# A change to a kernel

A Trainium2 kernel in raw Bass for eight cores. Each change is traced through the code before it is run; then its result is given, and at the end why.

## The inputs

From the reference program:

~~~python
kernel_name = 'mk_prb_d1_jaxref_2048_498bf7'
def setup_inputs(seed: int = 0):
    np.random.seed(seed)
    _w = jnp.asarray
    def _L0_attn_setup():
        import jax, jax.numpy as jnp
        import numpy as np
        H = 16
        KVH = 4
        G = H // KVH
        HD = 128
        D = 2048
        BASE = 10000.0
        def _rope(x, cos, sin):
            half = HD // 2
            x1, x2 = (x[..., :half], x[..., half:])
            return jnp.concatenate([x1 * cos - x2 * sin, x1 * sin + x2 * cos], axis=-1)
        key = jax.random.key(seed)
        ks = jax.random.split(key, 5)
        B, S = (2, 2048)
        x = jax.random.normal(ks[0], (B, S, D), dtype=jnp.float32)
        Wq = jax.random.normal(ks[1], (D, H * HD), dtype=jnp.float32) * 0.02
        Wk = jax.random.normal(ks[2], (D, KVH * HD), dtype=jnp.float32) * 0.02
        Wv = jax.random.normal(ks[3], (D, KVH * HD), dtype=jnp.float32) * 0.02
        Wo = jax.random.normal(ks[4], (H * HD, D), dtype=jnp.float32) * 0.02
        return {'x': x, 'Wq': Wq, 'Wk': Wk, 'Wv': Wv, 'Wo': Wo}
    _L0_attn_in = _L0_attn_setup()
    def _L0_ffn_setup():
        import jax, jax.numpy as jnp
        import numpy as np
        HIDDEN = 2048
        INTER = 8192
        MOE_INTER = 1024
        N_ROUTED = 8
        NUM_LOCAL = 8
        TOP_K = 2
        B, S = (4, 2048)
        def _mlp(x, gw, uw, dw):
            g = x @ gw.T
            u = x @ uw.T
            return g * jax.nn.sigmoid(g) * u @ dw.T
        key = jax.random.key(seed)
        ks = jax.random.split(key, 8)
        std = 0.02
        return {'hidden_states': jax.random.normal(ks[0], (B, S, HIDDEN), jnp.float32), 'router_weight': jax.random.normal(ks[1], (N_ROUTED, HIDDEN), jnp.float32) * std, 'sh_gate': jax.random.normal(ks[2], (INTER, HIDDEN), jnp.float32) * std, 'sh_up': jax.random.normal(ks[3], (INTER, HIDDEN), jnp.float32) * std, 'sh_down': jax.random.normal(ks[4], (HIDDEN, INTER), jnp.float32) * std, 'r_gate': jax.random.normal(ks[5], (MOE_INTER, HIDDEN), jnp.float32) * std, 'r_up': jax.random.normal(ks[6], (MOE_INTER, HIDDEN), jnp.float32) * std, 'r_down': jax.random.normal(ks[7], (HIDDEN, MOE_INTER), jnp.float32) * std}
    _L0_ffn_in = _L0_ffn_setup()
    _d = {
        "L0_attn_x": _L0_attn_in["x"],
        "L0_attn_Wq": _L0_attn_in["Wq"],
        "L0_attn_Wk": _L0_attn_in["Wk"],
        "L0_attn_Wv": _L0_attn_in["Wv"],
        "L0_attn_Wo": _L0_attn_in["Wo"],
        "L0_ffn_router_weight": _L0_ffn_in["router_weight"],
        "L0_ffn_sh_gate": _L0_ffn_in["sh_gate"],
        "L0_ffn_sh_up": _L0_ffn_in["sh_up"],
        "L0_ffn_sh_down": _L0_ffn_in["sh_down"],
        "L0_ffn_r_gate": _L0_ffn_in["r_gate"],
        "L0_ffn_r_up": _L0_ffn_in["r_up"],
        "L0_ffn_r_down": _L0_ffn_in["r_down"],
    }
    _x0 = _d["L0_attn_x"]
    _d["L0_attn_x"] = jax.random.normal(jax.random.fold_in(jax.random.key(seed), 1), (2, 8192, 2048), dtype=_x0.dtype)
    del _x0
    return _d
~~~

## The kernel

This version passes the check below. Parts that the changes do not touch are left out, as marked.

~~~python
import math
import numpy as np
import ml_dtypes
import concourse.bass as bass
import concourse.mybir as mybir
from concourse.bass_utils import run_bass_kernel_spmd
from concourse.alu_op_type import AluOpType
from contextlib import ExitStack
F32 = mybir.dt.float32
BF16 = mybir.dt.bfloat16
AF = mybir.ActivationFunctionType
AX = mybir.AxisListType.X
MUL, ADD, SUB = AluOpType.mult, AluOpType.add, AluOpType.subtract
EQ = AluOpType.is_equal
S = 8192
D = 2048
NO = S // 4
NCH = D // 128
NG = S // 512
NB = NO // 512
NSH, NRT = 64, 8
NK = NSH + NRT
NDC = NK + 16
PIECES = ((0, 32), (32, 64), (64, NDC))
NP = NK * NB
GU = 32 * NP
DOWN = 16 * NDC
QUADS = NDC // 8
NSLOTS = 15
FREE = 7
SCALE = 1.0 / math.sqrt(128.0)
ESHIFT = -20.0
def view(ap, extra, dims):
    return bass.AP(ap.tensor, ap.offset + extra,
                   [list(ap.ap[0])] + [list(d) for d in dims])
def attention_steps():
    out = []
    for blk in range(NB):
        for h in range(16):
            for kg in range(4 * blk + 4):
                for half in range(2):
                    out.append((16 * blk + h, blk, h, kg, half, max(-1, kg - 4 * blk)))
    return out
def build():
    nc = bass.Bass("TRN2", target_bir_lowering=False)
    def dram(name, shape, dt, kind):
        return nc.dram_tensor(name, shape, dt, kind=kind).ap()
    xb = dram("xb", [S, D], F32, "ExternalInput")
# ... lines 49 to 51 left out
    wq = dram("wq", [16, 128, D], F32, "ExternalInput")
    wgu = dram("wgu", [NK, 128, 2 * D], F32, "ExternalInput")
    wdo = dram("wdo", [16, 128, NDC * 128], F32, "ExternalInput")
    rw = dram("rw", [128, NCH * 8], F32, "ExternalInput")
    tabk = dram("tabk", [NG, 128, 1024], F32, "ExternalInput")
    tabq = dram("tabq", [NB, 128, 1024], F32, "ExternalInput")
    maskt = dram("maskt", [128, 512], BF16, "ExternalInput")
    ident = dram("ident", [128, 128], BF16, "ExternalInput")
    yt = dram("yt", [D, NO], F32, "ExternalOutput")
    wdo_b = dram("wdo_b", [16, 128, NDC * 128], BF16, "Internal")
    kv_d = dram("kv_d", [4, 128, NG, 1024], BF16, "Internal")
    q_d = dram("q_d", [NB * 16, 128, 512], BF16, "Internal")
    xn_d = dram("xn_d", [NB, 128, NCH, 512], BF16, "Internal")
    act_d = dram("act_d", [NB, 128, NDC, 512], BF16, "Internal")
    steps = attention_steps()
    NS = len(steps)
    NU = 16 * NB
    first = [s == 0 or steps[s - 1][0] != steps[s][0] for s in range(NS)]
    last = [s == NS - 1 or steps[s + 1][0] != steps[s][0] for s in range(NS)]
    end_of = [s for s in range(NS) if last[s]]
    RATE = (GU + NB * DOWN) * 0.88 / NS
    NSLOT = NS + 2
    spos = [int((s + 1) * RATE) for s in range(NSLOT + 2)]
    masks_to = []
    for s in range(NS):
        masks_to.append((masks_to[-1] if s else 0) + (steps[s][5] >= 0))
    NRING, NKVR, NQR = 4, 6, 3
    def gate_end(n):
        return 32 * n + 16
    def up_end(n):
        return 32 * n + 32
    def down_end(j):
        return GU + NDC * (j + 1)
    def tile_end(w):
        if w < NK:
            return up_end(NB * w + NB - 1)
        j, p = divmod(w - NK, 3)
        return down_end(j) - NDC + PIECES[p][1]
    NTILES = NK + 48 * NB
    def products(j, i):
        blk, d = divmod(j, 16)
        if d < 15:
            return (45 + QUADS) * blk + 3 * d + 1 + [q for q in range(3) if PIECES[q][0] <= i][-1]
        return (45 + QUADS) * blk + 46 + i // 8
    def tile_used(e, w):
        if w < NK:
            e.wait_ge(s_u, NB * (w + 1))
        else:
            j, p = divmod(w - NK, 3)
            e.wait_ge(s_dn, products(j, PIECES[p][1] - 1))
    with ExitStack() as top:
        def sem(name):
            return top.enter_context(nc.semaphore(name))
        def sems(name, n):
            return [sem(f"{name}{i}") for i in range(n)]
        s_const, s_msk = sem("ident_in"), sem("mask_in")
        s_set = sem("const_set")
        s_wk, s_wv = sems("wk_in", 4), sems("wv_in", 4)
        s_prep = sems("prep", 4)
        s_x = sems("x_in", 5)
        s_st, s_ag, s_sq = sem("ln_stats"), sem("ln_aggr"), sem("ln_sqrt")
        s_rc, s_nb, s_norm = sem("ln_rcp"), sem("ln_bias"), sem("ln_norm")
        s_xt, s_xev = sem("xt_done"), sem("xt_evac")
        s_tab = sems("tab_in", 2)
        s_k, s_v = sem("k_mm"), sem("v_mm")
        s_r1, s_rope, s_vc = sem("rope_parts"), sem("rope_done"), sem("v_copy")
        s_kvst = sems("kv_store", 2)
        s_xnst = sems("xn_store", 2)
        s_xq = sems("xq_in", NB)
        s_wq = sems("wq_in", 2)
        s_tq = sems("tabq_in", NB)
        s_q, s_qr1, s_qrope = sem("q_mm"), sem("qrope_parts"), sem("qrope_done")
        s_qst = sems("q_store", 3)
        s_rwi, s_rwc = sem("rw_in"), sem("rw_cast")
        s_rt, s_rs, s_re = sem("router_mm"), sem("router_step"), sem("router_exp")
        s_cw, s_dg = sem("comb_weight"), sem("comb_diag")
        s_cbm, s_cb = sem("comb_mm"), sem("comb_done")
        s_wg, s_wd = sems("gate_up_in", NRING), sems("down_in", NRING)
        s_u, s_dn = sem("up_mm"), sem("products_mm")
        s_kv = sems("kvc_in", NKVR)
        s_qi = sems("q_in", NQR)
        s_s, s_exp, s_mk, s_sum = sem("score_mm"), sem("exp_done"), sem("masked"), sem("summed")
        s_pv, s_f, s_hi, s_hl = sem("pv_mm"), sem("folded"), sem("sum_hi"), sem("sum_hilo")
        s_l, s_ri, s_nm = sem("rowsum_mm"), sem("rowsum_rcp"), sem("attn_norm")
        s_ast = sems("attn_store", 2)
        s_aost = sems("act_store", NB)
        s_in = sems("chunks_in", NSLOTS)
# ... lines 139 to 143 left out
        two = top.enter_context(nc.psum_tensor("bank01", [128, 1024], F32)).ap()
        b32 = [two[:, 0:512], two[:, 512:1024]]
        b32 += [top.enter_context(nc.psum_tensor(f"bank{i}", [128, 512], F32)).ap()
# ... lines 147 to 154 left out
        def put(name, cols, dt, at=None):
            size = cols * (4 if dt is F32 else 2)
            where = cursor[0] if at is None else at[0]
            where = (where + 31) // 32 * 32
            assert where + size <= 229344, (name, where + size)
            if at is None:
                cursor[0] = where + size
            else:
                at[0] = where + size
            return nc.alloc_sbuf_tensor_at(name, [128, cols], dt, offset=where).ap()
        idb = put("idb", 128, BF16)
        ones_b = put("ones_b", 128, BF16)
        ones_f = put("ones_f", 128, F32)
        msk = put("msk", 512, BF16)
        c_shift = put("c_shift", 1, F32)
        c_eps = put("c_eps", 1, F32)
        comb = put("comb", 4 * NB, F32)
        combB = [put(f"combB{i}", 512, F32) for i in range(NB)]
        ring_at = [cursor[0]]
        ring = [put(f"ring{i}", 4096, BF16) for i in range(NRING)]
        tab_at = [cursor[0]]
        kvr = [put(f"kvr{i}", 1024, BF16) for i in range(NKVR)]
        qt = [put(f"qt{i}", 512, BF16) for i in range(NQR)]
        tokens = cursor[0]
        xn = [put(f"xn{i}", NCH * 512, BF16) for i in range(NB)]
        shared = cursor[0]
        wkb = put("wkb", NCH * 512, BF16, ring_at)
        wvb = put("wvb", NCH * 512, BF16, ring_at)
        at0 = [tokens]
        xbuf = [put(f"xbuf{i}", D, F32, at0) for i in range(5)]
        xnt = [put(f"xnt{i}", D, BF16, at0) for i in range(4)]
        assert at0[0] <= shared
        tab = [put(f"tab{i}", 1024, F32, tab_at) for i in range(2)]
        at1 = [shared]
        xnfm = [put(f"xnfm{i}", NCH * 512, BF16, at1) for i in range(2)]
        kvt = [put(f"kvt{i}", 4096, BF16, at1) for i in range(2)]
        t1 = put("t1", 512, F32, at1)
        t2 = put("t2", 512, F32, at1)
        stt = [put(f"stt{i}", 24, F32, at1) for i in range(4)]
        mvb = [put(f"mvb{i}", 2, F32, at1) for i in range(4)]
        rstd = [put(f"rstd{i}", 1, F32, at1) for i in range(4)]
        nbias = [put(f"nbias{i}", 1, F32, at1) for i in range(4)]
        wqt = [put(f"wqt{i}", D, BF16, at1) for i in range(2)]
        tq = [put(f"tq{i}", 1024, F32, at1) for i in range(NB)]
        qst = [put(f"qst{i}", 512, BF16, at1) for i in range(3)]
        rwf = put("rwf", NCH * 8, F32, at1)
        rwb = put("rwb", NCH * 8, BF16, at1)
        lgs = put("lgs", 32, F32, at1)
        eqv = put("eqv", 32, F32, at1)
# ... lines 204 to 227 left out
        def pair(ap, a):
            c0 = 128 * max(a, 0)
            return view(ap, c0, [(512, 2), (1, 512 - c0)])
        def stage2_done(e):
            e.wait_ge(s_qrope, 16 * NB)
            e.wait_ge(s_cb, NB)
            for i in range(3):
                e.wait_ge(s_qst[i], 16 * len(range(i, 16 * NB, 3)))
        block = top.enter_context(nc.Block())
        @block.gpsimd
        def _(e):
            for t in range(4):
                e.wait_ge(s_x[t], 16)
                e.dma_start(out=wkb[:, D * t:D * t + D], in_=wk[t]).then_inc(s_wk[t], 16)
            for t in range(4):
                e.dma_start(out=wvb[:, D * t:D * t + D],
                            in_=wv[:, D * t:D * t + D]).then_inc(s_wv[t], 16)
            def load_tile(w):
                if w >= NRING:
                    tile_used(e, w - NRING)
                e.dma_start(out=ring[w % NRING][:, :], in_=wgu[w]).then_inc(s_wg[w % NRING], 16)
            for h in range(16):
                if h >= 2:
                    e.wait_ge(s_q, NB * (h - 1))
                else:
                    e.wait_ge(s_norm, 4 * NG - 8)
                e.dma_start(out=wqt[h % 2][:, :], in_=wq[h]).then_inc(s_wq[h % 2], 16)
                if h in (3, 6, 9, 12):
                    load_tile(h // 3 - 1)
            for w in range(4, NK):
                load_tile(w)
                i = w - 4
                if i < 48:
                    d, (lo_c, hi_c) = i // 3, PIECES[i % 3]
                    if i >= 4:
                        e.wait_ge(s_prep[i % 4], 16 * (i // 4))
                    e.dma_start(out=wdo_b[d][:, lo_c * 128:hi_c * 128],
                                in_=wdo[d][:, lo_c * 128:hi_c * 128]
                                ).then_inc(s_prep[i % 4], 16)
        @block.sync
        def _(e):
            def load_x(n):
                if n < 4 * NG:
                    if n >= 5:
                        e.wait_ge(s_norm, n - 4)
                    e.dma_start(out=xbuf[n % 5][:, :],
                                in_=xb[n * 128:(n + 1) * 128, :]).then_inc(s_x[n % 5], 16)
            def load_tab(g):
                if g < NG:
                    if g >= 2:
                        e.wait_ge(s_rope, 4 * (g - 1))
                    e.dma_start(out=tab[g % 2][:, :], in_=tabk[g]).then_inc(s_tab[g % 2], 16)
            load_x(0)
            e.dma_start(out=idb[:, :], in_=ident).then_inc(s_const, 16)
            for n in range(1, 5):
                load_x(n)
            load_tab(0)
            for n in range(5, 12):
                load_x(n)
            def load_own_tokens():
                e.wait_ge(s_norm, 4 * NG)
                e.wait_ge(s_xnst[0], 16 * (NG // 2))
                e.wait_ge(s_xnst[1], 16 * (NG // 2))
                for blk in range(NB):
                    if blk == 2:
                        e.wait_ge(s_xt, 4 * NG)
                    e.dma_start(out=xn[blk][:, :],
                                in_=xn_d[blk].rearrange("p c t -> p (c t)")).then_inc(s_xq[blk], 16)
                for blk in range(NB):
                    e.dma_start(out=tq[blk][:, :], in_=tabq[blk]).then_inc(s_tq[blk], 16)
            for g in range(NG):
                load_tab(g + 1)
                e.wait_ge(s_xev, 4 * g + 1)
# ... lines 301 to 303 left out
                for n in range(4 * g + 12, 4 * g + 16):
                    load_x(n)
                if g == NG - 1:
                    load_own_tokens()
                e.wait_ge(s_rope, 4 * (g + 1))
# ... lines 309 to 312 left out
            def load_kv(c):
                _, _, h, kg, _, _ = steps[2 * c]
                if c >= NKVR:
                    e.wait_ge(s_pv, 2 * (c - NKVR) + 2)
                e.dma_start(out=kvr[c % NKVR][:, :],
                            in_=kv_d[h // 4][:, kg, :]).then_inc(s_kv[c % NKVR], 16)
            def load_q(u):
                if u >= NQR:
                    e.wait_ge(s_s, end_of[u - NQR] + 1)
                e.dma_start(out=qt[u % NQR][:, :], in_=q_d[u]).then_inc(s_qi[u % NQR], 16)
            e.dma_start(out=rwf[:, :], in_=rw).then_inc(s_rwi, 16)
            e.dma_start(out=msk[:, :], in_=maskt).then_inc(s_msk, 16)
            e.wait_ge(s_kvst[0], 16 * (NG // 2))
            e.wait_ge(s_kvst[1], 16 * (NG // 2))
            for c in range(NKVR):
                load_kv(c)
            for n in range(16 * NB):
                h, blk = n // NB, n % NB
                e.wait_ge(s_qrope, n + 1)
                e.dma_start(out=q_d[16 * blk + h], in_=qst[n % 3][:, :]).then_inc(s_qst[n % 3], 16)
                if n >= 20 and n % 4 == 0 and n // 4 - 5 < NQR:
                    u = n // 4 - 5
                    e.wait_ge(s_qst[NB * u % 3], 16 * (NB * u // 3 + 1))
                    load_q(u)
            todo = []
            for w in range(NK, NTILES):
                todo.append((tile_end(w - NRING), "w", w))
            chunk_steps = [s for s in range(NS) if steps[s][4] == 0]
            for c in range(NKVR, NS // 2):
                todo.append((spos[chunk_steps[c - NKVR] + 2] + 1, "kv", c))
            for u in range(NQR, NU):
                todo.append((spos[end_of[u - NQR]] + 1, "q", u))
            for u in range(NU):
                todo.append((spos[end_of[u] + 3] + 4, "ast", u))
            for n in range(NP):
                todo.append((up_end(n) + 8, "ao", n))
            for i in range(QUADS * NB):
                blk, q = i // QUADS, i % QUADS
                if 8 * q < NK:
                    ready = up_end(NB * (8 * q + 7) + blk) + 40
                else:
                    ready = spos[end_of[16 * blk + 8 * (q - NK // 8) + 7] + 3] + 30
                if i < FREE:
                    free = 0
                elif i < NSLOTS:
                    free = up_end(NP - NB + (i - FREE) // 2)
                else:
                    old = i - NSLOTS
                    free = down_end(16 * (old // QUADS) + 15) - NDC + 8 * (old % QUADS) + 8
                todo.append((max(ready, free), "chunks", i))
            for j in range(16 * NB):
                todo.append((down_end(j - 3) + 3 if j >= 3 else GU + 10, "xr", j))
                todo.append((down_end(j) + 4, "y", j))
            stage2_done(e)
            for _, kind, i in sorted(todo):
                if kind == "w":
                    j, p = divmod(i - NK, 3)
                    d, (lo_c, hi_c) = j % 16, PIECES[p]
                    tile_used(e, i - NRING)
                    if j < 16:
                        t = i - NK
                        e.wait_ge(s_prep[t % 4], 16 * (t // 4 + 1))
                    e.dma_start(out=ring[i % NRING][:, 0:(hi_c - lo_c) * 128],
                                in_=wdo_b[d][:, lo_c * 128:hi_c * 128]
                                ).then_inc(s_wd[i % NRING], 16)
                elif kind == "kv":
                    load_kv(i)
                elif kind == "q":
                    load_q(i)
                elif kind == "ast":
                    e.wait_ge(s_nm, i + 1)
                    e.dma_start(out=act_d[i // 16][:, NK + i % 16, :],
                                in_=ast[i % 2][:, :]).then_inc(s_ast[i % 2], 16)
                elif kind == "ao":
# ... lines 387 to 390 left out
                elif kind == "chunks":
                    blk, q = i // QUADS, i % QUADS
                    if 8 * q < NK:
                        e.wait_ge(s_aost[blk], 16 * (8 * q + 8))
                    else:
                        done = 16 * blk + 8 * (q - NK // 8) + 8
                        e.wait_ge(s_ast[0], 8 * done)
                        e.wait_ge(s_ast[1], 8 * done)
                    if FREE <= i < NSLOTS:
                        e.wait_ge(s_u, NP - NB + (i - FREE) // 2 + 1)
                    elif i >= NSLOTS:
                        old, q8 = divmod(i - NSLOTS, QUADS)
                        e.wait_ge(s_dn, products(16 * old + 15, 8 * q8 + 7))
                    e.dma_start(out=slots[i % NSLOTS][:, :],
                                in_=act_d[blk][:, 8 * q:8 * q + 8, :].rearrange("p c t -> p (c t)")
                                ).then_inc(s_in[i % NSLOTS], 16)
                elif kind == "xr":
                    blk, d = i // 16, i % 16
                    if i == 0:
                        for b in range(NB):
                            e.wait_ge(s_aost[b], 16 * NK)
                    if i >= 3:
                        e.wait_ge(s_ev, i - 2)
                    e.dma_start(out=xr[i % 3][:, :],
                                in_=xot[d * 128:(d + 1) * 128, blk * 512:(blk + 1) * 512]
                                ).then_inc(s_xr[i % 3], 16)
                else:
                    blk, d = i // 16, i % 16
                    e.wait_ge(s_ev, i + 1)
                    e.dma_start(out=yt[d * 128:(d + 1) * 128, blk * 512:(blk + 1) * 512],
                                in_=outb[i % 3][:, :]).then_inc(s_y[i % 3], 16)
            for i in range(3):
                e.wait_ge(s_y[i], 16 * len(range(i, 16 * NB, 3)))
        @block.tensor
        def _(e):
            def transposes(n):
                e.wait_ge(s_norm, n + 1)
                if n >= 2:
                    e.wait_ge(s_xev, n - 1)
                for c in range(NCH):
                    tr = e.transpose(ptx[n % 2][c // 8][:, 128 * (c % 8):128 * (c % 8) + 128],
                                     xnt[n % 4][:, 128 * c:128 * c + 128], idb[:, :])
                tr.then_inc(s_xt, 1)
            e.wait_ge(s_const, 16)
            for n in range(4):
                transposes(n)
            def keys(i):
                g, t = i // 4, i % 4
                if t == 0:
                    e.wait_ge(s_xev, 4 * (g + 1))
                if g == 0:
                    e.wait_ge(s_wk[t], 16)
                if i >= 2:
                    e.wait_ge(s_rope, i - 1)
                for c in range(NCH):
                    mm = e.matmul(pk[i % 2], wkb[:, D * t + 128 * c:D * t + 128 * c + 128],
                                  xnfm[g % 2][:, 512 * c:512 * c + 512],
                                  start=(c == 0), stop=(c == NCH - 1))
                mm.then_inc(s_k, 1)
            def vals(i):
                g, t = i // 4, i % 4
                if i >= 2:
                    e.wait_ge(s_vc, i - 1)
                for c in range(NCH):
                    if i == 0 and c % 4 == 0:
                        e.wait_ge(s_wv[c // 4], 16)
                    mm = e.matmul(pv[i % 2],
                                  xnfm[g % 2][:, 512 * c + 128 * t:512 * c + 128 * t + 128],
                                  wvb[:, 512 * c:512 * c + 512],
                                  start=(c == 0), stop=(c == NCH - 1))
                mm.then_inc(s_v, 1)
            for i in range(4):
                keys(i)
                transposes(i + 4)
            for i in range(4):
                vals(i)
            for i in range(4, 4 * NG):
                keys(i)
                if i + 4 < 4 * NG:
                    transposes(i + 4)
                vals(i)
            e.wait_ge(s_xev, 4 * NG)
            def router(blk):
                if blk:
                    e.wait_ge(s_rs, 8 * (blk - 1) + 1)
                else:
                    e.wait_ge(s_rwc, 1)
                for t in range(4):
                    for c in range(NCH):
                        mm = e.matmul(prt[:, 8 * t:8 * t + 8],
                                      xn[blk][:, c * 512 + t * 128:c * 512 + t * 128 + 128],
                                      rwb[:, c * 8:(c + 1) * 8],
                                      start=(c == 0), stop=(c == NCH - 1))
                mm.then_inc(s_rt, 1)
            def broadcast(blk):
                e.wait_ge(s_dg, blk + 1)
                e.wait_ge(s_set, 4)
                if blk:
                    e.wait_ge(s_cb, blk)
                e.matmul(pcb, ones_f[:, :], dg[:, :], start=True, stop=True).then_inc(s_cbm, 1)
            for n in range(16 * NB):
# ... lines 492 to 505 left out
                if n >= 16 and n % 8 == 0 and n < 48:
                    broadcast(n // 8 - 2)
            e.wait_ge(s_rope, 4 * NG)
            e.wait_ge(s_vc, 4 * NG)
            def scores(s):
                u, blk, h, kg, half, a = steps[s]
# ... lines 512 to 515 left out
                if first[s]:
                    e.wait_ge(s_qi[u % NQR], 16 * (u // NQR + 1))
                if half == 0:
                    c = s // 2
                    e.wait_ge(s_kv[c % NKVR], 16 * (c // NKVR + 1))
                if s:
                    e.wait_ge(s_exp, s)
# ... lines 523 to 544 left out
            def row_sums(u):
                e.wait_ge(s_hl, u + 1)
                e.wait_ge(s_set, 4)
                if u:
                    e.wait_ge(s_ri, u)
                e.matmul(psL, ones_b[:, :], hi[:, :], start=True, stop=False)
                e.matmul(psL, ones_b[:, :], lo[:, :], start=False, stop=True).then_inc(s_l, 1)
            done = 0
            slot = 0
            def attend():
                nonlocal slot
                while slot < NSLOT and spos[slot] <= done:
                    if slot < NS:
                        scores(slot)
                    if 1 <= slot <= NS:
                        values(slot - 1)
                    if slot >= 2 and last[slot - 2]:
                        row_sums(steps[slot - 2][0])
                    slot += 1
            for n in range(NP):
                w, blk = n // NB, n % NB
                if blk == 0:
                    e.wait_ge(s_wg[w % NRING], 16 * (w // NRING + 1))
                if n >= 2:
                    e.wait_ge(s_o1, n - 1)
                for c in range(NCH):
                    mm = e.matmul(psG[n % 2], ring[w % NRING][:, c * 128:(c + 1) * 128],
                                  xn[blk][:, c * 512:(c + 1) * 512],
                                  start=(c == 0), stop=(c == NCH - 1))
# ... lines 574 to 579 left out
                for c in range(NCH):
                    mm = e.matmul(psU, ring[w % NRING][:, D + c * 128:D + (c + 1) * 128],
                                  xn[blk][:, c * 512:(c + 1) * 512],
                                  start=(c == 0), stop=(c == NCH - 1))
# ... lines 584 to 586 left out
                    attend()
            e.wait_ge(s_o1, NP)
            for j in range(16 * NB):
                blk, d = j // 16, j % 16
                if j >= 2:
                    e.wait_ge(s_ev, j - 1)
                for i in range(NDC):
                    p = [q for q in range(3) if PIECES[q][0] <= i][-1]
                    lo_c, hi_c = PIECES[p]
                    w = NK + 3 * j + p
                    g = QUADS * blk + i // 8
                    if i == lo_c:
                        e.wait_ge(s_wd[w % NRING], 16 * ((w - NK) // NRING + 1))
                    if d == 0 and i % 8 == 0:
                        e.wait_ge(s_in[g % NSLOTS], 16 * (g // NSLOTS + 1))
                    mm = e.matmul(psG[j % 2],
                                  ring[w % NRING][:, (i - lo_c) * 128:(i - lo_c + 1) * 128],
                                  slots[g % NSLOTS][:, (i % 8) * 512:(i % 8) * 512 + 512],
                                  start=(i == 0), stop=(i == NDC - 1))
                    if i == hi_c - 1 or (d == 15 and i % 8 == 7):
                        mm.then_inc(s_dn, 1)
                    done += 1
                    attend()
        @block.vector
        def _(e):
            e.memset(c_shift[:, :], ESHIFT).then_inc(s_set, 1)
            e.memset(c_eps[:, :], 1e-5).then_inc(s_set, 1)
            e.memset(ones_b[:, :], 1.0).then_inc(s_set, 1)
            e.memset(ones_f[:, :], 1.0).then_inc(s_set, 1)
            def stats(n):
                if n >= 4 * NG:
                    return
                b = n % 4
                e.wait_ge(s_x[n % 5], 16 * (n // 5 + 1))
                if n >= 4:
                    e.wait_ge(s_ag, n - 3)
                for i in range(4):
                    op = e.bn_stats(stt[b][:, 6 * i:6 * i + 6],
                                    xbuf[n % 5][:, 512 * i:512 * i + 512])
                op.then_inc(s_st, 1)
                e.wait_ge(s_st, n + 1)
                if n >= 4:
                    e.wait_ge(s_nb, n - 3)
                e.bn_aggr(mvb[b][:, :], stt[b][:, :]).then_inc(s_ag, 1)
            def scales(n):
                if n >= 4 * NG:
                    return
                b = n % 4
                e.wait_ge(s_sq, n + 1)
                e.reciprocal(rstd[b][:, :], rstd[b][:, :]).then_inc(s_rc, 1)
                e.wait_ge(s_rc, n + 1)
                if n >= 4:
                    e.wait_ge(s_norm, n - 3)
                e.scalar_tensor_tensor(nbias[b][:, :], mvb[b][:, 0:1], -1.0, rstd[b][:, :],
                                       MUL, MUL).then_inc(s_nb, 1)
            def rotate(src, cs, dst, s_part, s_done, n):
                if n:
                    e.wait_ge(s_done, n)
                e.tensor_tensor(t1[:, :], src, cs[:, 0:512], MUL)
                e.tensor_tensor(t2[0:64, :], src[64:128, :], cs[64:128, 512:1024], MUL)
                e.tensor_tensor(t2[64:128, :], src[0:64, :], cs[0:64, 512:1024],
                                MUL).then_inc(s_part, 1)
                e.wait_ge(s_part, n + 1)
                e.tensor_tensor(dst, t1[:, :], t2[:, :], ADD).then_inc(s_done, 1)
            for n in range(8):
                stats(n)
                if n:
                    scales(n - 1)
            for i in range(4 * NG):
                g, t = i // 4, i % 4
                scales(i + 7)
                stats(i + 8)
                e.wait_ge(s_k, i + 1)
                if t == 0:
                    e.wait_ge(s_tab[g % 2], 16 * (g // 2 + 1))
                    if g >= 2:
                        e.wait_ge(s_kvst[g % 2], 16 * (g // 2))
                rotate(pk[i % 2], tab[g % 2], kvt[g % 2][:, 1024 * t:1024 * t + 512],
                       s_r1, s_rope, i)
            def router(blk):
                r0 = 8 * blk
                e.wait_ge(s_rt, blk + 1)
                if blk:
                    e.wait_ge(s_rs, r0)
                lg = view(lgs, 0, [(8, 4), (1, 8)])
                eq = view(eqv, 0, [(8, 4), (1, 8)])
                e.tensor_copy(lgs[:, :], prt[:, 0:32]).then_inc(s_rs, 1)
                e.wait_ge(s_rs, r0 + 1)
                e.reduce_max(m1[:, :], lg, axis=AX).then_inc(s_rs, 1)
                e.wait_ge(s_rs, r0 + 2)
                e.tensor_tensor(eq, lg, view(m1, 0, [(1, 4), (0, 8)]), EQ).then_inc(s_rs, 1)
                e.wait_ge(s_rs, r0 + 3)
                e.scalar_tensor_tensor(eqv[:, :], eqv[:, :], -1e30, lgs[:, :],
                                       MUL, ADD).then_inc(s_rs, 1)
                e.wait_ge(s_rs, r0 + 4)
                e.reduce_max(m2[:, :], eq, axis=AX).then_inc(s_rs, 1)
                e.wait_ge(s_rs, r0 + 5)
                e.tensor_tensor(m2[:, :], m2[:, :], m1[:, :], SUB).then_inc(s_rs, 1)
# ... lines 685 to 692 left out
                e.scalar_tensor_tensor(c, evv[:, :], 1.0, svv[:, :], ADD,
                                       MUL).then_inc(s_cw, 1)
                e.wait_ge(s_cw, blk + 1)
                if blk:
                    e.wait_ge(s_cbm, blk)
                for t in range(4):
                    op = e.tensor_scalar(dg[:, 128 * t:128 * t + 128], idb[:, :],
                                         comb[:, 4 * blk + t:4 * blk + t + 1], None, MUL)
                op.then_inc(s_dg, 1)
            e.wait_ge(s_rwi, 16)
            e.tensor_copy(rwb[:, :], rwf[:, :]).then_inc(s_rwc, 1)
            for n in range(16 * NB):
                h, blk = n // NB, n % NB
                e.wait_ge(s_q, n + 1)
                if h == 0:
                    e.wait_ge(s_tq[blk], 16)
                    if n == 0:
                        e.wait_ge(s_rope, 4 * NG)
                if n >= 3:
                    e.wait_ge(s_qst[n % 3], 16 * (n // 3))
                rotate(pq[n % 2], tq[blk], qst[n % 3][:, :], s_qr1, s_qrope, n)
                if n >= 8 and n % 8 == 1 and n < 40:
                    router(n // 8 - 1)
                if n >= 8 and n % 8 == 3 and n < 40:
                    weights(n // 8 - 1)
            stage2_done(e)
            e.wait_ge(s_msk, 16)
            def mask(s):
                u, blk, h, kg, half, a = steps[s]
                e.wait_ge(s_exp, s + 1)
                part = view(esb[s % 3], 128 * a, [(512, 2), (1, 128)])
                e.tensor_tensor(part, part, view(msk, 256 * half, [(128, 2), (1, 128)]),
                                MUL).then_inc(s_mk, 1)
            def add_up(s):
# ... lines 727 to 730 left out
                if first[s]:
                    if u:
                        e.wait_ge(s_f, u)
                    e.tensor_copy(acc[:, :], esb[s % 3][:, :]).then_inc(s_sum, 1)
                else:
                    e.wait_ge(s_sum, s)
                    e.tensor_tensor(pair(acc, a), pair(acc, a), pair(esb[s % 3], a),
                                    ADD).then_inc(s_sum, 1)
            def fold_sums(u):
                e.wait_ge(s_sum, end_of[u] + 1)
                if u:
                    e.wait_ge(s_hl, u)
                e.tensor_tensor(fold[:, :], acc[:, 0:512], acc[:, 512:1024], ADD).then_inc(s_f, 1)
                e.wait_ge(s_f, u + 1)
                if u:
                    e.wait_ge(s_l, u)
                e.tensor_copy(hi[:, :], fold[:, :]).then_inc(s_hi, 1)
                e.wait_ge(s_hi, u + 1)
                e.tensor_tensor(lo[:, :], fold[:, :], hi[:, :], SUB).then_inc(s_hl, 1)
            def normalise(u):
                e.wait_ge(s_l, u + 1)
                if u:
                    e.wait_ge(s_nm, u)
                e.reciprocal(rinv[:, :], psL).then_inc(s_ri, 1)
                e.wait_ge(s_ri, u + 1)
                if u >= 2:
                    e.wait_ge(s_ast[u % 2], 16 * (u // 2))
                e.tensor_tensor(ast[u % 2][:, :], psO[u % 2], rinv[:, :], MUL).then_inc(s_nm, 1)
            def gate(u):
                e.wait_ge(s_th, u + 1)
                if u:
                    e.wait_ge(s_act, u)
                e.scalar_tensor_tensor(gt[:, :], th[u % 2][:, :], 1.0, psG[u % 2],
                                       ADD, MUL).then_inc(s_o1, 1)
# ... lines 765 to 779 left out
            def result(j):
                e.wait_ge(s_dn, products(j, NDC - 1))
                e.wait_ge(s_xr[j % 3], 16 * (j // 3 + 1))
                if j >= 3:
                    e.wait_ge(s_y[j % 3], 16 * (j // 3))
                e.tensor_tensor(outb[j % 3][:, :], psG[j % 2], xr[j % 3][:, :],
                                ADD).then_inc(s_ev, 1)
            todo = []
            for s in range(NS):
# ... lines 789 to 791 left out
                if last[s]:
                    todo.append((spos[s + 1] + 0.2, "fold", steps[s][0]))
                    todo.append((spos[s + 3] + 0.1, "norm", steps[s][0]))
            for u in range(NP):
                todo.append((gate_end(u) + 6.3, "gate", u))
# ... lines 797 to 799 left out
            for _, kind, i in sorted(todo):
# ... lines 801 to 804 left out
                elif kind == "fold":
                    fold_sums(i)
                elif kind == "norm":
                    normalise(i)
                elif kind == "gate":
                    gate(i)
                elif kind == "up":
                    up(i)
                else:
                    result(i)
        @block.scalar
        def _(e):
            e.wait_ge(s_set, 2)
            def root(n):
                if n < 4 * NG:
                    b = n % 4
                    e.wait_ge(s_ag, n + 1)
                    if n >= 4:
                        e.wait_ge(s_norm, n - 3)
                    e.activation(rstd[b][:, :], mvb[b][:, 1:2], AF.Sqrt,
                                 bias=c_eps[:, :]).then_inc(s_sq, 1)
            def norm(n):
                if n < 4 * NG:
                    b = n % 4
                    e.wait_ge(s_nb, n + 1)
                    if n >= 4:
                        e.wait_ge(s_xt, n - 3)
                    e.activation(xnt[b][:, :], xbuf[n % 5][:, :], AF.Identity,
                                 bias=nbias[b][:, :], scale=rstd[b][:, :]).then_inc(s_norm, 1)
            def evacuate(n):
                if n < 4 * NG:
                    g, t = n // 4, n % 4
                    e.wait_ge(s_xt, n + 1)
                    if t == 0 and g >= 2:
                        e.wait_ge(s_v, 4 * (g - 1))
                        e.wait_ge(s_xnst[g % 2], 16 * (g // 2))
                    e.copy(view(xnfm[g % 2], 128 * t, [(512, 8), (1, 128)]),
                           view(ptx[n % 2][0], 0, [(128, 8), (1, 128)]))
                    e.copy(view(xnfm[g % 2], 4096 + 128 * t, [(512, 8), (1, 128)]),
                           view(ptx[n % 2][1], 0, [(128, 8), (1, 128)])).then_inc(s_xev, 1)
            def copy_v(i):
                g, t = i // 4, i % 4
                e.wait_ge(s_v, i + 1)
                if t == 0 and g >= 2:
                    e.wait_ge(s_kvst[g % 2], 16 * (g // 2))
                e.copy(view(kvt[g % 2], 512 + 128 * t, [(1024, 4), (1, 128)]),
                       view(pv[i % 2], 0, [(128, 4), (1, 128)])).then_inc(s_vc, 1)
            for n in range(3):
                root(n)
                norm(n)
            for n in range(4):
                evacuate(n)
                root(n + 3)
                norm(n + 3)
            root(7)
            for i in range(4):
                if i:
                    norm(i + 6)
                evacuate(i + 4)
                root(i + 8)
            for i in range(4):
                copy_v(i)
            for i in range(4, 4 * NG):
                norm(i + 6)
                evacuate(i + 4)
                copy_v(i)
                root(i + 8)
            for blk in range(NB):
                e.wait_ge(s_rs, 8 * blk + 6)
                if blk:
                    e.wait_ge(s_cw, blk)
                e.activation(evv[:, :], m2[:, :], AF.Exp).then_inc(s_re, 1)
                e.wait_ge(s_cbm, blk + 1)
                e.copy(combB[blk][:, :], pcb).then_inc(s_cb, 1)
            stage2_done(e)
            def exps(s):
                a = steps[s][5]
                e.wait_ge(s_s, s + 1)
                if s >= 3:
                    e.wait_ge(s_pv, s - 2)
                    e.wait_ge(s_sum, s - 2)
                c0 = 128 * max(a, 0)
                e.activation(pair(esb[s % 3], a), view(psS, c0, [(512, 2), (1, 512 - c0)]),
                             AF.Exp, bias=c_shift[:, :], scale=SCALE).then_inc(s_exp, 1)
            def tanh(u):
                e.wait_ge(s_g, u + 1)
                if u >= 2:
                    e.wait_ge(s_o1, u - 1)
                e.activation(th[u % 2][:, :], psG[u % 2], AF.Tanh, scale=0.5).then_inc(s_th, 1)
# ... lines 894 to 901 left out
def _group_order(r):
    j = 4 * np.arange(128)
    return np.concatenate([j + q for q in [r] + [q for q in range(4) if q != r]])
# ... lines 905 to 913 left out
    def rows(w, parts):
        return np.asarray(w, f).reshape(parts, 128, -1).transpose(1, 0, 2)
    def packed(w, n):
        return np.asarray(w, f).reshape(NCH, 128, n, 128).transpose(2, 1, 0, 3).reshape(n, 128, D)
# ... lines 918 to 964 left out
~~~

## The check

Each version is built for the chip and then run in the instruction-level simulator with its race detector on. The run must end, and the outputs must be finite and agree with the reference within bounds. A version can fail by a data race, a semaphore race, a deadlock, NaN or inf, wrong values, a read of memory that it has not written, or a refusal by the build. The simulator fills memory that was never written with NaN and refuses most reads of bytes that still belong to an earlier tile. The race detector takes semaphore waits and drains, with what follows from them, as order. Queue order serves between TensorE's matmuls and transposes, except in the row-tile case below; on another engine it does not order a compute instruction's write after an earlier compute instruction's read, whatever the distance. It also counts as data races, when nothing orders them, two engines on one PSUM bank and 32-partition quadrant, reads included; two matmuls from different row tiles of one tiling mode into one bank and quadrant; and two Pool instructions in which different Q7 cores both read or both write the same 16 partitions, the cores being counted from each operand's start partition. A wait on an engine's compute instruction covers its earlier compute instructions. Most reads of SBUF or PSUM bytes last written under another tensor's name are refused, padding included.

## Change 1, to the kernel above

~~~diff
--- before.py
+++ after.py
@@ -75,19 +75,26 @@
     masks_to = []
     for s in range(NS):
         masks_to.append((masks_to[-1] if s else 0) + (steps[s][5] >= 0))
-    NRING, NKVR, NQR = 4, 6, 3
+    NRING, NKVR, NQR, NX = 4, 6, 3, 6
     def gate_end(n):
         return 32 * n + 16
     def up_end(n):
         return 32 * n + 32
     def down_end(j):
         return GU + NDC * (j + 1)
+    def column(j):
+        blk, d = divmod(j, 16)
+        return 15 - d if blk % 2 else d
+    def tile_of(j, p):
+        return NK + 3 * (j - j // 16) + p
+    last_use = {tile_of(j, p): (j, p) for j in range(16 * NB) for p in range(3)}
+    column_of = {tile_of(j, 0): column(j) for j in range(16 * NB)}
     def tile_end(w):
         if w < NK:
             return up_end(NB * w + NB - 1)
-        j, p = divmod(w - NK, 3)
+        j, p = last_use[w]
         return down_end(j) - NDC + PIECES[p][1]
-    NTILES = NK + 48 * NB
+    NTILES = tile_of(16 * NB - 1, 2) + 1
     def products(j, i):
         blk, d = divmod(j, 16)
         if d < 15:
@@ -97,7 +104,7 @@
         if w < NK:
             e.wait_ge(s_u, NB * (w + 1))
         else:
-            j, p = divmod(w - NK, 3)
+            j, p = last_use[w]
             e.wait_ge(s_dn, products(j, PIECES[p][1] - 1))
     with ExitStack() as top:
         def sem(name):
@@ -108,7 +115,7 @@
         s_set = sem("const_set")
         s_wk, s_wv = sems("wk_in", 4), sems("wv_in", 4)
         s_prep = sems("prep", 4)
-        s_x = sems("x_in", 5)
+        s_x = sems("x_in", NX)
         s_st, s_ag, s_sq = sem("ln_stats"), sem("ln_aggr"), sem("ln_sqrt")
         s_rc, s_nb, s_norm = sem("ln_rcp"), sem("ln_bias"), sem("ln_norm")
         s_xt, s_xev = sem("xt_done"), sem("xt_evac")
@@ -181,7 +188,7 @@
         wkb = put("wkb", NCH * 512, BF16, ring_at)
         wvb = put("wvb", NCH * 512, BF16, ring_at)
         at0 = [tokens]
-        xbuf = [put(f"xbuf{i}", D, F32, at0) for i in range(5)]
+        xbuf = [put(f"xbuf{i}", D, F32, at0) for i in range(NX)]
         xnt = [put(f"xnt{i}", D, BF16, at0) for i in range(4)]
         assert at0[0] <= shared
         tab = [put(f"tab{i}", 1024, F32, tab_at) for i in range(2)]
@@ -268,10 +275,10 @@
         def _(e):
             def load_x(n):
                 if n < 4 * NG:
-                    if n >= 5:
-                        e.wait_ge(s_norm, n - 4)
-                    e.dma_start(out=xbuf[n % 5][:, :],
-                                in_=xb[n * 128:(n + 1) * 128, :]).then_inc(s_x[n % 5], 16)
+                    if n >= NX:
+                        e.wait_ge(s_norm, n - NX + 1)
+                    e.dma_start(out=xbuf[n % NX][:, :],
+                                in_=xb[n * 128:(n + 1) * 128, :]).then_inc(s_x[n % NX], 16)
             def load_tab(g):
                 if g < NG:
                     if g >= 2:
@@ -284,6 +291,7 @@
             load_tab(0)
             for n in range(5, 12):
                 load_x(n)
+            e.dma_start(out=rwf[:, :], in_=rw).then_inc(s_rwi, 16)
             def load_own_tokens():
                 e.wait_ge(s_norm, 4 * NG)
                 e.wait_ge(s_xnst[0], 16 * (NG // 2))
@@ -320,7 +328,6 @@
                 if u >= NQR:
                     e.wait_ge(s_s, end_of[u - NQR] + 1)
                 e.dma_start(out=qt[u % NQR][:, :], in_=q_d[u]).then_inc(s_qi[u % NQR], 16)
-            e.dma_start(out=rwf[:, :], in_=rw).then_inc(s_rwi, 16)
             e.dma_start(out=msk[:, :], in_=maskt).then_inc(s_msk, 16)
             e.wait_ge(s_kvst[0], 16 * (NG // 2))
             e.wait_ge(s_kvst[1], 16 * (NG // 2))
@@ -366,11 +373,10 @@
             stage2_done(e)
             for _, kind, i in sorted(todo):
                 if kind == "w":
-                    j, p = divmod(i - NK, 3)
-                    d, (lo_c, hi_c) = j % 16, PIECES[p]
+                    t = i - NK
+                    d, (lo_c, hi_c) = column_of[i - t % 3], PIECES[t % 3]
                     tile_used(e, i - NRING)
-                    if j < 16:
-                        t = i - NK
+                    if t < 48:
                         e.wait_ge(s_prep[t % 4], 16 * (t // 4 + 1))
                     e.dma_start(out=ring[i % NRING][:, 0:(hi_c - lo_c) * 128],
                                 in_=wdo_b[d][:, lo_c * 128:hi_c * 128]
@@ -405,7 +411,7 @@
                                 in_=act_d[blk][:, 8 * q:8 * q + 8, :].rearrange("p c t -> p (c t)")
                                 ).then_inc(s_in[i % NSLOTS], 16)
                 elif kind == "xr":
-                    blk, d = i // 16, i % 16
+                    blk, d = i // 16, column(i)
                     if i == 0:
                         for b in range(NB):
                             e.wait_ge(s_aost[b], 16 * NK)
@@ -415,7 +421,7 @@
                                 in_=xot[d * 128:(d + 1) * 128, blk * 512:(blk + 1) * 512]
                                 ).then_inc(s_xr[i % 3], 16)
                 else:
-                    blk, d = i // 16, i % 16
+                    blk, d = i // 16, column(i)
                     e.wait_ge(s_ev, i + 1)
                     e.dma_start(out=yt[d * 128:(d + 1) * 128, blk * 512:(blk + 1) * 512],
                                 in_=outb[i % 3][:, :]).then_inc(s_y[i % 3], 16)
@@ -461,8 +467,8 @@
                 mm.then_inc(s_v, 1)
             for i in range(4):
                 keys(i)
+            for i in range(4):
                 transposes(i + 4)
-            for i in range(4):
                 vals(i)
             for i in range(4, 4 * NG):
                 keys(i)
@@ -593,7 +599,7 @@
                 for i in range(NDC):
                     p = [q for q in range(3) if PIECES[q][0] <= i][-1]
                     lo_c, hi_c = PIECES[p]
-                    w = NK + 3 * j + p
+                    w = tile_of(j, p)
                     g = QUADS * blk + i // 8
                     if i == lo_c:
                         e.wait_ge(s_wd[w % NRING], 16 * ((w - NK) // NRING + 1))
@@ -617,12 +623,12 @@
                 if n >= 4 * NG:
                     return
                 b = n % 4
-                e.wait_ge(s_x[n % 5], 16 * (n // 5 + 1))
+                e.wait_ge(s_x[n % NX], 16 * (n // NX + 1))
                 if n >= 4:
                     e.wait_ge(s_ag, n - 3)
                 for i in range(4):
                     op = e.bn_stats(stt[b][:, 6 * i:6 * i + 6],
-                                    xbuf[n % 5][:, 512 * i:512 * i + 512])
+                                    xbuf[n % NX][:, 512 * i:512 * i + 512])
                 op.then_inc(s_st, 1)
                 e.wait_ge(s_st, n + 1)
                 if n >= 4:
@@ -648,14 +654,15 @@
                                 MUL).then_inc(s_part, 1)
                 e.wait_ge(s_part, n + 1)
                 e.tensor_tensor(dst, t1[:, :], t2[:, :], ADD).then_inc(s_done, 1)
-            for n in range(8):
+            for n in range(5):
                 stats(n)
-                if n:
-                    scales(n - 1)
+                scales(n)
+            seen = [5, 6, 7, 8, 11, 12, 14]
             for i in range(4 * NG):
                 g, t = i // 4, i % 4
-                scales(i + 7)
-                stats(i + 8)
+                if i >= 6:
+                    scales(i + 7)
+                    stats(i + 8)
                 e.wait_ge(s_k, i + 1)
                 if t == 0:
                     e.wait_ge(s_tab[g % 2], 16 * (g // 2 + 1))
@@ -663,6 +670,11 @@
                         e.wait_ge(s_kvst[g % 2], 16 * (g // 2))
                 rotate(pk[i % 2], tab[g % 2], kvt[g % 2][:, 1024 * t:1024 * t + 512],
                        s_r1, s_rope, i)
+                if i < 6:
+                    for n in range(seen[i], seen[i + 1]):
+                        stats(n)
+                        if n < 13:
+                            scales(n)
             def router(blk):
                 r0 = 8 * blk
                 e.wait_ge(s_rt, blk + 1)
@@ -699,8 +711,6 @@
                     op = e.tensor_scalar(dg[:, 128 * t:128 * t + 128], idb[:, :],
                                          comb[:, 4 * blk + t:4 * blk + t + 1], None, MUL)
                 op.then_inc(s_dg, 1)
-            e.wait_ge(s_rwi, 16)
-            e.tensor_copy(rwb[:, :], rwf[:, :]).then_inc(s_rwc, 1)
             for n in range(16 * NB):
                 h, blk = n // NB, n % NB
                 e.wait_ge(s_q, n + 1)
@@ -711,6 +721,9 @@
                 if n >= 3:
                     e.wait_ge(s_qst[n % 3], 16 * (n // 3))
                 rotate(pq[n % 2], tq[blk], qst[n % 3][:, :], s_qr1, s_qrope, n)
+                if n == 0:
+                    e.wait_ge(s_rwi, 16)
+                    e.tensor_copy(rwb[:, :], rwf[:, :]).then_inc(s_rwc, 1)
                 if n >= 8 and n % 8 == 1 and n < 40:
                     router(n // 8 - 1)
                 if n >= 8 and n % 8 == 3 and n < 40:
@@ -815,6 +828,7 @@
         @block.scalar
         def _(e):
             e.wait_ge(s_set, 2)
+            e.activation(nbias[3][:, :], c_eps[:, :], AF.Sqrt, bias=c_eps[:, :])
             def root(n):
                 if n < 4 * NG:
                     b = n % 4
@@ -829,7 +843,7 @@
                     e.wait_ge(s_nb, n + 1)
                     if n >= 4:
                         e.wait_ge(s_xt, n - 3)
-                    e.activation(xnt[b][:, :], xbuf[n % 5][:, :], AF.Identity,
+                    e.activation(xnt[b][:, :], xbuf[n % NX][:, :], AF.Identity,
                                  bias=nbias[b][:, :], scale=rstd[b][:, :]).then_inc(s_norm, 1)
             def evacuate(n):
                 if n < 4 * NG:
@@ -849,23 +863,19 @@
                     e.wait_ge(s_kvst[g % 2], 16 * (g // 2))
                 e.copy(view(kvt[g % 2], 512 + 128 * t, [(1024, 4), (1, 128)]),
                        view(pv[i % 2], 0, [(128, 4), (1, 128)])).then_inc(s_vc, 1)
-            for n in range(3):
+            for n in range(4):
                 root(n)
                 norm(n)
-            for n in range(4):
-                evacuate(n)
-                root(n + 3)
-                norm(n + 3)
+                if n:
+                    evacuate(n - 1)
+            evacuate(3)
+            for n in range(4, 7):
+                root(n)
+                norm(n)
             root(7)
-            for i in range(4):
+            for i in range(4 * NG):
                 if i:
                     norm(i + 6)
-                evacuate(i + 4)
-                root(i + 8)
-            for i in range(4):
-                copy_v(i)
-            for i in range(4, 4 * NG):
-                norm(i + 6)
                 evacuate(i + 4)
                 copy_v(i)
                 root(i + 8)
~~~

### Trace

1. The diff in order.
 - `NX = 6`: `s_x` and `xbuf` go from 5 to 6 slots; `load_x`, `stats` and `norm` index with `% NX`.
 - `column`, `tile_of`, `last_use`, `column_of`: odd blocks walk the down columns backwards, and the two products at a block boundary share three ring tiles. `tile_end`, `NTILES`, `tile_used`, the sync "w", "xr" and "y" branches and TensorE's `w` follow.
 - The `rwf` DMA moves up; the `rwb` cast moves behind `rotate` for n = 0.
 - TensorE prologue: all of keys 0..3, then transposes 4..7 interleaved with vals.
 - VectorE prologue: stats and scales 0..4, then the `seen` table.
 - ScalarE: an extra Sqrt into `nbias[3]`, a new prologue order, one loop for all `copy_v`.

2. Does the sixth `xbuf` fit? It holds 6*8192 = 49152 B, plus `xnt` 4*4096 = 16384, so 65536 from `tokens`. `xn` is 4*16384 = 65536. Everything between the ring and `tokens` has a size divisible by 32, so no padding enters. `assert at0[0] <= shared` holds with equality.

3. The overlay has moved: `xn[2]` now covers `xbuf4` and `xbuf5`, and `xn[3]` covers `xnt0..3`. `load_own_tokens` opens with `e.wait_ge(s_norm, 4 * NG)`, so every read of `xbuf` is over (the norms follow the stats through `s_nb`). At `blk == 2` it adds `e.wait_ge(s_xt, 4 * NG)`, before the one tile that lies on `xnt`. Both overlays are ordered.

4. Slot reuse in `load_x`: n = 6 waits `s_norm >= 1`, which is norm(0); n = 63 waits 58, norm(57), same slot 3. `stats(n)` waits `16 * (n // 6 + 1)`: n = 5 gives 16, n = 6 gives 32 on slot 0. A second DMA on one semaphore is issued only after the first was consumed, so no two share a count in flight. gpsimd's `s_x[t] >= 16` still means tiles 0..3.

5. The extra ScalarE instruction writes `nbias[3]` without an increment. Who writes it next? VectorE's `scales(3)`, behind `s_sq >= 4`. That increment is root(3) on ScalarE, later than the extra activation, and a wait on a compute instruction covers the engine's earlier compute instructions. Its input and bias `c_eps` were set before `s_set` reached 2. sqrt(2e-5) is finite, and `norm(3)` reads the bias only after `s_nb >= 4`.

6. Can the new prologues deadlock? First trips: ScalarE runs root0, norm0, root1, norm1, evac0, root2, norm2, evac1, root3, norm3, evac2, evac3. transposes(2) needs `s_xev >= 1` (evac0, behind norm1 only), transposes(3) needs evac1. VectorE's scales(4) needs root(4), whose conditions are `s_ag >= 5` and `s_norm >= 1`; it comes after evac3. All are reachable.
 Next, keys(0) needs `s_xev >= 4`, which evac3 gives. VectorE i = 0 rotates, then stats(5), scales(5); root5 needs `s_ag >= 6`. i = 1 does 6, i = 2 does 7: root7 follows norm6, which needs `s_nb >= 7` and `s_xt >= 3`. keys(2) and keys(3) need `s_rope` 1 and 2, given by i = 0 and 1.

7. The middle is the tight place. At i = 3 VectorE does stats and scales 8, 9, 10.
 - scales(8) needs root(8), behind evac4 and copy_v(0). TensorE has finished keys(3), so transposes(4) (`s_norm >= 5`) and vals(0) run.
 - scales(9) needs root9 behind norm7, evac5, copy_v1; transposes(5) needs norm5.
 - scales(10) needs root10 behind norm8, evac6, copy_v2; vals(2) needs `s_vc >= 1`.
 None waits on a later VectorE rotate.
 At i = 4, keys(4) needs `s_xev >= 8`: evac7 comes before root(11) in ScalarE's queue, and transposes(7) needs norm7, done. Then stats(11) lets root(11) pass. At i = 5, keys(5) needs vals(4) with `s_vc >= 3` and `s_rope >= 4`; evac8 waits `s_xnst[0] >= 16`, a sync store in lines left out, and stats(12) needs x12, for which sync asks `s_norm >= 7`. x13..x15 need 8, 9, 10, with norm9 in ScalarE i = 3. `seen[5:7]` gives stats 12, 13 and scales 12 only; i = 6 does scales(13), stats(14). Each index appears once. From there both queues run the earlier steady pattern.

8. Buffers under the new order: `stats` waits `s_ag >= n-3` for `stt`, `s_nb >= n-3` for `mvb`; `root` and `scales` wait `s_norm >= n-3`. These waits travel with the functions. On the TensorE side, `ptx` reuse has `s_xev >= n-1`, `pk` has `s_rope`, `pv` has `s_vc`. evac8's `s_v >= 4` means vals(3), which follows all of keys 0..3, so `xnfm[0]` is free.

9. `rwf` is written earlier. Its bytes lie in the `at1` run after `shared`, which no `at0` buffer passes; `s_rwi` has one increment. The cast now waits for rotate n = 0, hence `s_q >= 1`. TensorE's `router` waits `s_rwc`; its call is in the left-out lines of the q loop. A router(0) ahead of the first q product would hang, but nothing shows that, and VectorE consumes router(0) only at n = 9.

10. Shared tiles: j = 15 gives `NK + 45 + p`, j = 16 gives `NK + 3*15 + p`, the same; `column(15) = column(16) = 15`. j = 31 and 32 give `NK + 90 + p`, both column 0; j = 47, 48 give `NK + 135 + p`, both column 15. The dict comprehension keeps the later j, so `tile_used` waits for j = 16. For tile t = 49, which replaces t = 45: `products(16, 31)` = 56 + 1 = 57. Block 0 makes 45 + 11 = 56 increments, and j = 16 at i = 31 makes the 57th. No overwrite occurs before the second use.

11. Ring depth: during j = 16, three slots are held and the fourth takes t = 48, freed by t = 44 (j = 14, p = 2). TensorE's `s_wd` wait for j = 16 repeats a met value. NK = 72 is a multiple of 4, so slots and counts agree. `NTILES` = NK + 183; t = 182 is the last, j = 63. `tile_end` is monotone, so the "w" entries stay in order and each waits for TensorE work earlier than its sort key's successors. Chunk 15 at j = 15's first quad and xr 18 at `down_end(15) + 3` precede t = 49 at `down_end(15) + 32`. No cycle.

12. Does the data match? `column_of[i - t % 3]` names the column; t < 48 covers columns 0..15 in order, matching gpsimd's `wdo_b` pieces and `s_prep` counts. Later tiles reread pieces already waited for. "xr" and "y" use `column(i)`, while `result(j)` and `d == 15` use product order, as the increments do.

13. Forecast: no fault was found. The riskiest access is the t = 49 load over a tile used twice, closed by `j, p = last_use[w]`. The remaining doubt is the unseen position of `router(0)` against the moved cast. A pass is expected.

Verdict before the run: it passes the check (chance of passing: 88 in 100).

### Result

The version passed the check. It also gave the right result on a Trainium2 chip.

## Why change 1 passed

A near version deadlocked:

~~~text
DeadlockException: Deadlock detected!
simulate(): machine quiescent with 5 timeline(s) still parked — deadlock:
  Core 0: ACT waits for DVE, DVE waits for PE, PE waits for ACT.
  Core 0: ACT is stuck at I-44203 (EventSemaphore, just before kernel.py:838): ln_aggr (Sem122) is 10 and must be >= 11. DVE I-33721 (BNStatsAggregate, kernel.py:636) would add 1, but comes 16 instructions after I-33705, where DVE is stuck; 53 more instructions would add to it.
[cut]
~~~

From that version to this one:

~~~diff
--- before.py
+++ after.py
@@ -658,5 +658,5 @@
                 stats(n)
                 scales(n)
-            seen = [5, 6, 7, 8, 10, 12, 14]
+            seen = [5, 6, 7, 8, 11, 12, 14]
             for i in range(4 * NG):
                 g, t = i // 4, i % 4
~~~

The tightest place is the early VectorE loop, where `seen[i]` to `seen[i + 1]` decides which `stats` follow which `rotate`. ScalarE runs `norm(8)`, `evacuate(6)`, `copy_v(2)`, `root(10)`, and only in the next trip `evacuate(7)`. `root(10)` waits `s_ag >= 11`, which `stats(10)` supplies. TensorE's `keys(4)` waits `s_xev >= 8`, which is `evacuate(7)`, and VectorE's trip i = 4 opens with `e.wait_ge(s_k, i + 1)`, that is 5.

So `stats(10)` must run before trip 4's wait. `seen = [5, 6, 7, 8, 11, 12, 14]` puts 8, 9 and 10 in trip 3. `stats(11)` may come after trip 4's rotate, because `evacuate(7)` stands ahead of `root(11)`.

The near version's 10 in that list moved `stats(10)` behind trip 4's wait. Its message matches: ACT waits for `ln_aggr` at 10 that must be 11, the supplying `BNStatsAggregate` lies 16 instructions beyond where DVE is stuck, and DVE waits for PE, PE for ACT. The printed part of the message does not name the DVE and PE waits. By the code they are the `s_k` wait that opens trip 4, which lies 16 instructions before the `bn_aggr` of `stats(10)`, and the `s_xev` wait in `keys(4)`. The rule comes from the code and the message: queues run in order, so an increment behind a wait that depends on it never comes.

The trace in hindsight. The forecast was right. Step 7 decided it: it put `stats` 8, 9, 10 in trip 3, found `root10` behind `evac6` and `copy_v2`, and `evac7` ahead of `root(11)`. It did not spell out that `evac7` stands behind `root(10)`, the edge that closes the near version's cycle. The recounts hold: 65536 bytes in step 2, `s_norm >= 58` for tile 63, 57 products for tile 49, 183 down tiles. Step 7 on the `s_xnst` store and step 9 on the place of the `router(0)` call leaned on left-out lines; the pass settles that neither hangs in the simulator, and the chip run gave the right result.

To carry over. When a prologue is redistributed over in-order engine queues, take each increment that moved and check that it is issued before the first wait on its own engine which depends, through the other queues, on the consumer of that increment.
